# A change to a kernel

A Trainium2 kernel in raw Bass. Each change is traced through the code before it is run; then its result is given, and at the end why.

## The inputs

From the reference program:

~~~python
kernel_name = 'mk_gnn_resnorm_d4_gnn_r32_e9d445'
~~~

The reference program's inputs, by name, type and shape:

~~~text
x: float32 [50000, 128]
src: int32 [25000]
dst: int32 [25000]
edge_attr_64: float32 [25000, 64]
edge_weight: float32 [25000]
L0_gnn_W_fc: float32 [128, 128]
L0_gnn_w_attn: float32 [16]
L0_gnn_bias: float32 [128]
L1_gnn_W_src: float32 [128, 128]
L1_gnn_W_dst: float32 [128, 128]
L1_gnn_attn: float32 [8, 16]
L1_gnn_W_out: float32 [128, 128]
L1_gnn_b_out: float32 [128]
L1_gnn_gamma: float32 [128]
L1_gnn_beta: float32 [128]
L2_gnn_Ws: float32 [3, 128, 128]
L2_gnn_att_src: float32 [3, 128]
L2_gnn_att_dst: float32 [3, 128]
L2_gnn_bias: float32 [3, 128]
L3_gnn_W1: float32 [320, 256]
L3_gnn_b1: float32 [256]
L3_gnn_W2: float32 [256, 128]
L3_gnn_b2: float32 [128]
~~~

## The kernel

This version passes the check below. Parts that the changes do not touch are left out, as marked.

~~~python
import concourse.bass as bass
from concourse import mybir
from contextlib import ExitStack
fp32 = mybir.dt.float32
i32 = mybir.dt.int32
bf16 = mybir.dt.bfloat16
ALU = mybir.AluOpType
ACT = mybir.ActivationFunctionType
AX = mybir.AxisListType
P = 128
N_NODES = 50000
N_EDGES = 25000
D = 128
HEADS = 8
HD = D // HEADS
J = -(-N_EDGES // P)
SLOTS = P * J
ET = 4
EG = J // ET
NT = 8
NGRP = -(-N_NODES // (P * NT))
NPAD = NGRP * P * NT
TAIL = (N_NODES - (NGRP - 1) * P * NT) // NT
EXT = D + 2
ROWS = SLOTS + N_NODES
# ... lines 26 to 31 stand in the diff
    def __init__(self, eng, sem):
        self.base = sem.base if isinstance(sem, From) else 0
        self.sem = sem.sem if isinstance(sem, From) else sem
        self.eng, self.off, self.n = eng, self.base, 0
    def start(self, g, per, shift=0):
        self.off, self.n, self.per = g * per + (shift + self.base), 0, per
    def finish(self):
        assert self.n == self.per, (self.n, self.per)
    def inc(self, ins):
        self.n += 1
        ins.then_inc(self.sem, 1)
    def sync(self):
        hold(self.eng, self.sem, self.off + self.n)
    def fused(self):
        self.eng.wait_ge(self.sem, self.off + self.n)
    def link(self, ins):
        self.inc(ins)
        self.sync()
class From:
    def __init__(self, sem, base):
        self.sem, self.base = sem, base
def hold(eng, sem, value):
    if isinstance(sem, From):
        sem, value = sem.sem, value + sem.base
    eng.wait_ge(sem, value)
    if not isinstance(value, int):
        eng.nop(nofuse=True)
def load_store(load, store, eng):
    load(0, 0, 0, True)
    load(1, 1, 0, True)
    for g in range(2):
        store(g, g, 0, True)
        load(g + 2, g, 1, False)
    with eng.Fori(1, PAIRS - 1) as t:
        for b in range(2):
            store(t * 2 + b, b, t, False)
            load(t * 2 + b + 2, b, t + 1, False)
    store(EG - 3, 0, PAIRS - 1, False)
# ... lines 70 to 90 stand in the diff
    body(0, 0, 0, True)
    body(1, 1, 0, True)
    with eng.Fori(1, PAIRS) as t:
        body(t * 2, 0, t, False)
        body(t * 2 + 1, 1, t, False)
    body(EG - 1, 0, PAIRS, False)
def build(nc, x, src, dst, ew, ea, w0t, w_attn, bias0, w_src, w_dst, attn, w_out, b_out, gamma, beta,
          w2, a_src, a_dst, b2, w31, b31, w32, b32, out):
    ctx = ExitStack()
    with ctx:
        def sb(name, shape, dt=fp32):
            return ctx.enter_context(nc.sbuf_tensor(name, shape, dt))
        def sem(name):
            return ctx.enter_context(nc.semaphore(name))
        def two(name):
            return [sem(f"{name}{b}") for b in range(2)]
# ... lines 107 to 114 left out
        acc = dram("acc", (N_NODES + P, D))
# ... lines 116 to 125 left out
        cont = sb("cont", [P, J + 1])
# ... lines 127 to 139 left out
        gsrc = sb("gsrc", [P, J], i32)
# ... lines 141 to 146 left out
        cur2 = sb("cur2", [P, 2, ET], i32)
# ... lines 148 to 166 left out
        H = sb("H", [P, J, EXT])
        S = sb("S", [P, HEADS, J])
        F = sb("F", [P, HEADS, J])
        B = sb("B", [P, HEADS, J])
# ... lines 171 to 179 left out
        bufa = sb("bufa", [P, 2, NT, D])
        bufb = sb("bufb", [P, 2, NT, D])
        bufc = sb("bufc", [P, NT, D])
        bufd = sb("bufd", [P, NT, D])
# ... lines 184 to 187 left out
        w0a = bufd[:, 2, :]
# ... lines 189 to 191 left out
        srep = bufd[:, ET:2 * ET, :]
# ... lines 193 to 195 left out
        real = sb("real", [P, J])
        spare = sb("spare", [P, 1])
        spare_i = sb("spare_i", [P, 1], i32)
# ... lines 199 to 205 stand in the diff
        def dense_buf(n):
# ... lines 207 to 212 stand in the diff
        def bc(ap, n):
            return ap.unsqueeze(1).broadcast_to([P, n, D])
        def rows4(ap, g):
            return ap[0:SLOTS, :].rearrange("(p j) w -> p j w", p=P)[:, bass.ds(g * ET, ET), :]
        def node_rows(ap, g, off=0, parts=P):
            return ap[bass.ds(off + g * (P * NT), parts * NT), :].rearrange("(p r) w -> p r w", r=NT)
# ... lines 219 to 225 left out
        s_gmap = two("s_rows_looked_up")
        K6, K5 = range(6), range(5)
        s_ga = [two(f"s_gathered{k}_") for k in K6]
        s_idx = sem("s_indices_copied")
        at = [0]
        def idx(n):
            at[0] += n * EG
            return From(s_idx, at[0] - n * EG)
        gi0, s_scq, s_mapq, gi1, gi2, gi3, gi4, s_asq, gi5 = (idx(n) for n in (2, 2, 2, 2, 1, 1, 1, 1, 2))
# ... lines 235 to 238 left out
        s_he = [sem(f"s_h_kept{k}") for k in K5]
        s_sv = [sem(f"s_scored{k}") for k in (0, 1)]
        s_xst = two("s_x0dst_stored")
        s_sm = [sem(f"s_softmax{k}") for k in K5]
# ... lines 243 to 250 stand in the diff
        s_xo = [sem(f"s_slot_out{k}") for k in K5]
        s_sg = {k: sem(f"s_slot_sigmoid{k}") for k in (2, 3, 4)}
        s_ct = {k: sem(f"s_slot_turned{k}") for k in (1, 2, 3)}
# ... lines 254 to 256 left out
        s_wt, s_we, s_wm = sem("s_agg_turned"), sem("s_agg_T_kept"), sem("s_wout_product")
        s_rc = {k: sem(f"s_slot_rstd{k}") for k in (0, 1, 4)}
        s_rc2 = sem("s_slot_rstd_second")
        s_cs = [two(f"s_slots_stored{k}_") for k in K5]
        s_asc = two("s_acc_rows_scattered")
# ... lines 262 to 265 left out
        s_A = [sem(f"s_dense_A{n}") for n in range(5)]
        s_Bm = [sem(f"s_dense_B{m}") for m in range(3)]
        s_rd = [sem(f"s_dense_rstd{n}") for n in range(4)]
# ... lines 269 to 274 left out
        s_dx1 = two("s_x1_stored")
        s_dx3 = two("s_x3_stored")
        s_dt2 = [sem(f"s_t2_stored{m}") for m in range(3)]
        s_el = two("s_edge_attr_loaded")
        s_ma = sem("s_message_act")
# ... lines 280 to 294 stand in the diff
        DB = [1, 1, 2 + 2 * NT]
        mark = {}
        block = ctx.enter_context(nc.Block())
        N_LOADS = 26
        heads = [HEADS, HEADS, 1, 1, 1]
        @block.vector
        def _(dve):
            v = nc.vector
            c = Chain(dve, s_vset)
            for t, val in ((half, -0.5), (zero, 0.0), (one, 1.0)):
# ... lines 305 to 367 left out
            def spread(c, to, val, k_moved, sem_moved, name):
# ... lines 369 to 380 left out
            def stats(c, src_of, n, which, b):
                c.sync()
                for i in range(n):
                    c.inc(v.bn_stats(st[:, which, i, :], src_of(i)))
                c.sync()
                for i in range(n):
                    c.inc(v.bn_aggr(mvs[:, which, b, i, :], st[:, which, i, :]))
            def scale(c, src_of, dst_of, n, which, b):
                for i in range(n):
                    c.inc(v.tensor_scalar(dst_of(i), src_of(i), mvs[:, which, b, i, 0:1], rs[:, which, b, i:i + 1],
                                          ALU.subtract, ALU.mult))
            def softmax(k):
# ... lines 393 to 447 left out
                c.link(v.tensor_tensor(S[:, 0:nh, :], S[:, 0:nh, :], B[:, 0:nh, :], ALU.subtract))
                if k >= 2:
                    c.link(v.tensor_tensor(es[:], es[:], B[:, 0, :], ALU.subtract))
# ... lines 451 to 453 left out
                for h in hs:
                    c.inc(v.tensor_tensor_scan(F[:, h, :], cont[:, 0:J], S[:, h, :], 0.0, ALU.mult, ALU.add))
                c.sync()
                mark[f"sums{k}"] = c.n
# ... lines 458 to 485 stand in the diff
                c.link(v.tensor_copy(Cf[:, 0:D + nh], PS[0][:, 0:D + nh]))
                mark[f"cf{k}"] = c.n
# ... lines 488 to 498 left out
            def slot_update(k):
                def quad(t, b):
                    return t[:, b * ET:(b + 1) * ET, :]
                def aggregate(g, b, r, first):
                    c = Chain(dve, s_agg[k])
                    c.start(g, AGG[k])
                    hold(dve, s_cl[k][b], r * CLD[k] + CLD[k])
                    for i in range(ET):
                        hj = H[:, bass.ds(g * ET + i, 1), 0:D].rearrange("p a f -> p (a f)")
                        c.inc(v.scalar_tensor_tensor(hj, Cf[:, 0:D], firstm[:, bass.ds(g * ET + i, 1)], hj, ALU.mult, ALU.add))
                    c.sync()
                    if k >= 2:
                        for i in range(ET):
# ... lines 512 to 523 stand in the diff
                        c.inc(v.tensor_tensor(to, hg, B[:, 0, bass.ds(g * ET, ET)].unsqueeze(2).broadcast_to([P, ET, D]), ALU.mult))
                    else:
                        c.inc(v.tensor_tensor(to.rearrange("p j (h f) -> p j h f", f=HD),
                                              hg.rearrange("p j (h f) -> p j h f", f=HD),
                                              B[:, :, bass.ds(g * ET, ET)].rearrange("p h j -> p j h").unsqueeze(3).broadcast_to([P, ET, HEADS, HD]),
                                              ALU.mult))
                    if k == 0:
                        c.sync()
                        c.link(v.tensor_tensor(to, to, bufa[:, b, 0:ET, :], ALU.add))
                        c.inc(v.tensor_tensor(to, to, bc(bias_bc[:], ET), ALU.add))
                        stats(c, lambda i: bufc[:, b * ET + i, :], ET, 0, b)
# ... lines 535 to 582 left out
                def out2(g, b, r, first):
# ... lines 584 to 591 left out
                def y4(g, b, r, first):
# ... lines 593 to 598 left out
                    c.link(v.tensor_tensor(t, bufa[:, b, 0:ET, :], quad(bufd, b), ALU.add))
                    c.inc(v.tensor_tensor(t, t, bufa[:, b, ET:2 * ET, :], ALU.add))
                    stats(c, lambda i: bufb[:, b, ET + i, :], ET, 0, b)
                    c.finish()
                def out4(g, b, r, first):
                    c = Chain(dve, s_xo[4])
                    c.start(g, ET)
                    hold(dve, s_rc[4], g * 2 + 2)
                    hold(dve, s_y[4], g * (2 + 2 * ET) + 2 + 2 * ET)
                    stored_before(g, b, r, first)
                    scale(c, lambda i: bufb[:, b, ET + i, :], lambda i: bufb[:, b, i, :], ET, 0, b)
# ... lines 610 to 618 stand in the diff
                hold(dve, s_mm[0], g + 1)
                v.tensor_copy(S[:, :, bass.ds(g * ET, ET)].rearrange("p h j -> p j h"),
                              PS[6 + b][:, 0:ET * HEADS].rearrange("p (j h) -> p j h", h=HEADS)).then_inc(s_sv[0], 1)
            groups(dve, score0)
            scan_messages(0, softmax(0))
            slot_update(0)
            def dense_a1(g, b, r, first):
                c = Chain(dve, s_A[0])
                c.start(g, DA1)
                hold(dve, s_da_, g + 1)
                stats(c, lambda i: da[:, b, i, :], NT, 0, b)
# ... lines 630 to 667 left out
            def dense_b(m):
                def body(g, b, r, first):
                    c = Chain(dve, s_Bm[m])
                    c.start(g, DB[m])
                    hold(dve, s_dS[m], g * 3 + 3)
                    if m == 0:
                        hold(dve, s_A[3], g * DA4 + DA4)
                        if not first:
                            hold(dve, s_dN, g * NT - NT)
                    else:
                        hold(dve, s_Bm[m - 1], g * DB[m - 1] + DB[m - 1])
                    c.inc(v.tensor_tensor(dxm[:, b], dx2[:, b] if m == 0 else dxm[:, b], dsig[:, m], ALU.add))
                    if m == 2:
                        c.sync()
                        c.inc(v.tensor_tensor(dxm[:, b], dxm[:, b], dx2[:, b], ALU.add))
                        stats(c, lambda i: dxm[:, b, i, :], NT, 3, b)
                    c.finish()
# ... lines 685 to 703 left out
            def dedup(g, b, r, first):
# ... lines 705 to 720 left out
                c.link(v.tensor_tensor(cnt[:], cnt[:], real[:, bass.ds(g * ET, ET)], ALU.mult))
# ... lines 722 to 728 left out
                c.finish()
            groups(dve, dedup)
            dve.wait_ge(s_mv, EG * MV)
            def final_stats(g, b, r, first):
# ... lines 733 to 750 stand in the diff
            def move(to, of, sem_):
                a.activation(to, of, ACT.Copy).then_inc(sem_, 1)
            act.wait_ge(s_ld, 16 * N_LOADS)
            act.wait_ge(s_vset, 4)
            a.activation(lew[:], lew[:], ACT.Ln, bias=one[:, 0:1]).then_inc(s_aset, 1)
            def project(k):
                def body(g, b, r, first):
                    hold(act, s_tr[k], g + 1)
                    if not first:
                        hold(act, s_mm[k], g - 1)
                    move(bufT[:, b, 0:ET, :], PS[b][:, :].rearrange("p (j f) -> p j f", f=P), s_ev[k])
                    move(bufT[:, b, ET:2 * ET, :], PS[2 + b][:, :].rearrange("p (j f) -> p j f", f=P), s_ev[k])
                    hold(act, s_mm[k], g + 1)
                    move(H[:, bass.ds(g * ET, ET), 0:D], PS[4 + b][:, :].rearrange("p (j f) -> p j f", f=D), s_he[k])
                    if k == 1:
                        if not first:
                            hold(act, s_sv[1], g * 3 - 3)
                        a.activation(bufb[:, b, 0:ET, :], PS[6 + b][:, :].rearrange("p (j f) -> p j f", f=D),
                                     ACT.Copy, scale=0.2).then_inc(s_he[1], 1)
                groups(act, body)
            def exps(k):
                nh = heads[k]
                act.wait_ge(s_sm[k], mark[f"exp{k}"])
                a.activation(S[:, 0:nh, :], S[:, 0:nh, :], ACT.Exp).then_inc(s_exp, 1)
                if k >= 2:
                    a.activation(es[:], es[:], ACT.Exp).then_inc(s_exp, 1)
            def slot_update(k):
                if k == 0:
                    return
                def turn_agg(g, b, r, first):
                    hold(act, s_wt, g + 1)
                    if not first:
                        hold(act, s_wm, g)
                    move(bufT[:, 0, 0:ET, :], PS[0][:, :].rearrange("p (j f) -> p j f", f=P), s_we)
                def sigmoid(g, b, r, first):
# ... lines 786 to 793 stand in the diff
                        hold(act, s_cm[k], g)
                    move(bufT[:, 1, 0:ET, :], PS[1][:, :].rearrange("p (j f) -> p j f", f=P), s_ce[k])
                    hold(act, s_cm[k], g + 1)
# ... lines 797 to 802 left out
                    move(sdt[:, bass.ds(g * ET, 3), :], r3[:, :, D:EXT], s_cr[k])
                    move(sdt[:, bass.ds(g * ET + 3, 1), :], r4[:, :, D:EXT], s_cr[k])
# ... lines 805 to 808 left out
            def dense_m(m):
                banks = 5 if m == 0 else 2
                def body(g, b, r, first):
                    for q in range(2):
                        hold(act, s_dT[m], g * 2 + q + 1)
                        if q == 0 and not (isinstance(g, int) and g == 0):
                            hold(act, s_dM[m], g * 3)
                        move(dT[:, m, q * ET:(q + 1) * ET, :], PS[q][:, :].rearrange("p (j f) -> p j f", f=P), s_dE[m])
                    if not (isinstance(g, int) and g == 0):
                        hold(act, s_Bm[m], g * DB[m])
                        hold(act, s_dt2[m], g * 16)
                    for q, w in enumerate((3, 3, 2)):
                        hold(act, s_dM[m], g * 3 + q + 1)
                        a.activation(dsig[:, m, 3 * q:3 * q + w, :],
                                     PS[banks + q][:, 0:w * EXT].rearrange("p (j e) -> p j e", e=EXT)[:, :, 0:D],
                                     ACT.Sigmoid).then_inc(s_dS[m], 1)
                    for q, w in enumerate((3, 3, 2)):
                        move(trow[:, m, 3 * q:3 * q + w, :],
                             PS[banks + q][:, 0:w * EXT].rearrange("p (j e) -> p j e", e=EXT), s_dR[m])
                return body
            def dense_scale(g, b, r, first):
# ... lines 830 to 832 left out
                for i in range(NT):
                    a.activation(dx3[:, b, i, :], dxm[:, b, i, :], ACT.Identity, scale=rs[:, 3, b, i:i + 1],
                                 bias=nmr[:, b, i:i + 1]).then_inc(s_dN, 1)
            project(0)
            exps(0)
            act.wait_ge(s_agg[0], EG * AGG[0])
            skewed(act, [(dense_m(2), 3), (dense_m(0), 2), (dense_scale, 3), (dense_m(1), 2)])
            for q in range(2):
                act.wait_ge(s_cs[0][q], (PAIRS + 1 - q) * CST[0])
                act.wait_ge(s_dx1[q], (PAIRS + 1 - q) * 16)
                act.wait_ge(s_dx3[q], (PAIRS + 1 - q) * 32)
# ... lines 844 to 850 left out
            for k in (2, 3, 4):
                act.wait_ge(s_agg[k - 1], EG * AGG[k - 1])
# ... lines 853 to 858 left out
                for q in range(2):
                    act.wait_ge(s_cs[k - 1][q], (PAIRS + 1 - q) * CST[k - 1])
                slot_update(k)
            for q in range(2):
                act.wait_ge(s_cs[4][q], (PAIRS + 1 - q) * CST[4])
                act.wait_ge(s_asc[q], (PAIRS + 1 - q) * 64)
            def message(g, b, r, first):
# ... lines 866 to 870 left out
                for q in range(2):
                    a.activation(bufT[:, 1, q * ET:(q + 1) * ET, :], PS[4 + q][:, :].rearrange("p (j f) -> p j f", f=P),
                                 ACT.Relu, bias=b31c[:, q:q + 1]).then_inc(s_ma, 1)
                hold(act, s_mp, g * MP + 3)
                move(bufd[:, 0:ET, :], PS[6][:, :].rearrange("p (j f) -> p j f", f=D), s_ma)
                hold(act, s_mp, g * MP + 4)
                if not first:
# ... lines 878 to 883 stand in the diff
            def mm(to, w, m, start=True, stop=True):
                return t.matmul(to, w, m, start=start, stop=stop)
            pe.wait_ge(s_pset, 9)
            pe.wait_ge(s_vset, mark["rep"])
            t.transpose(PS[0][:, 0:P], bufc[:, 0, :], ident[:])
            t.transpose(PS[0][:, P:2 * P], bufc[:, 1, :], ident[:])
            for n in range(4):
                last = t.transpose(PS[1][0:8, n * P:(n + 1) * P], crep[:, n, :], ident[:])
            last.then_inc(s_eset, 1)
# ... lines 893 to 896 left out
            def project(k):
                def body(g, b, r, first):
                    hold(pe, s_ga[k][b], r * 128 + 128)
                    for i in range(ET):
                        t.transpose(PS[b][:, i * P:(i + 1) * P], bufa[:, b, i, :], ident[:])
                    for i in range(ET):
                        last = t.transpose(PS[2 + b][:, i * P:(i + 1) * P], bufa[:, b, ET + i, :], ident[:])
                    last.then_inc(s_tr[k], 1)
                    hold(pe, s_ev[k], g * 2 + 2)
                    if not first:
                        hold(pe, s_he[k], (g - 1) * (k + 1))
                        hold(pe, s_sv[k], g - 1 if k == 0 else g * 3 - 5)
                    for i in range(ET):
                        xs, xd = bufT[:, b, i, :], bufT[:, b, ET + i, :]
                        o = PS[4 + b][:, i * D:(i + 1) * D]
                        if k == 0:
                            e = PS[6 + b][:, i * HEADS:(i + 1) * HEADS]
                            mm(o, xs, w0[:, 0:D])
                            mm(e, xs, w0[:, D:D + HEADS], stop=False)
                            last = mm(e, xd, w0[:, D:D + HEADS], start=False)
                        else:
                            e = PS[6 + b][:, i * D:(i + 1) * D]
                            mm(o, xs, wsrc[:])
                            mm(e, xs, wsrc[:], stop=False)
                            last = mm(e, xd, wdst[:], start=False)
                    last.then_inc(s_mm[k], 1)
                groups(pe, body)
            def softmax(k):
                nh = heads[k]
# ... lines 926 to 928 left out
                for d in "fb":
                    pe.wait_ge(s_sm[k], mark[f"col{d}{k}"])
                    t.transpose(PS[0][0:nh, 0:P], colv[:, 0:nh], ident[:]).then_inc(s_moved, 1)
# ... lines 932 to 938 stand in the diff
                for i in range(n):
                    o = PS[to + i // 3][:, (i % 3) * EXT:(i % 3 + 1) * EXT]
                    mm(o, xT(i), wext[:, m, :], stop=False)
                    last = mm(o, ones3[:], b3[:, m, :], start=False)
                return last
            def slot_update(k):
                if k in (0, 4):
                    return
                def turn_agg(g, b, r, first):
                    hold(pe, s_agg[1], g * AGG[1] + AGG[1])
                    if not (isinstance(g, int) and g == 0):
                        hold(pe, s_we, g)
                    for i in range(ET):
                        last = t.transpose(PS[0][:, i * P:(i + 1) * P], bufc[:, b * ET + i, :], ident[:])
                    last.then_inc(s_wt, 1)
                def times_wout(g, b, r, first):
# ... lines 955 to 957 left out
                    for i in range(ET):
                        o = PS[2][:, i * D:(i + 1) * D]
                        mm(o, bufT[:, 0, i, :], wout[:], stop=False)
                        last = mm(o, ones3[:], b3[:, 3, 0:D], start=False)
                    last.then_inc(s_wm, 1)
                def turn_out(g, b, r, first):
# ... lines 964 to 966 left out
                    for i in range(ET):
                        last = t.transpose(PS[1][:, i * P:(i + 1) * P], bufb[:, b, i, :], ident[:])
                    last.then_inc(s_ct[k], 1)
# ... lines 970 to 978 left out
            def dense_m(m):
                banks = 5 if m == 0 else 2
                def body(g, b, r, first):
                    hold(pe, s_A[3] if m == 0 else s_Bm[m - 1], g * (DA4 if m == 0 else 1) + (DA4 if m == 0 else 1))
                    before = {0: (2, 1), 1: (0, 0), 2: (1, 0)}[m]
                    for q in range(2):
                        if m == 0:
                            if not (isinstance(g, int) and g == 0):
                                hold(pe, s_dE[2], g * 2 - 2 + q + 1)
                        elif m == 1:
                            hold(pe, s_dE[0], g * 2 + q + 1)
                        else:
                            if isinstance(g, int) and g == EG - 1:
                                hold(pe, s_dE[1], g * 2 + q + 1)
                            else:
                                hold(pe, s_dE[1], g * 2 + q + 1)
                        for i in range(ET):
                            xi = (dx2 if m == 0 else dxm)[:, b, q * ET + i, :]
                            last = t.transpose(PS[q][:, i * P:(i + 1) * P], xi, ident[:])
                        last.then_inc(s_dT[m], 1)
                    if m == 0:
                        if not (isinstance(g, int) and g == 0):
                            hold(pe, s_dR[0], g * 3)
                    elif m == 1:
                        if not (isinstance(g, int) and g == 0):
                            hold(pe, s_dR[2], g * 3)
                    else:
                        hold(pe, s_dR[1], g * 3 + 3)
                    for i in range(NT):
                        if i % ET == 0:
                            hold(pe, s_dE[m], g * 2 + i // ET + 1)
                        o = PS[banks + i // 3][:, (i % 3) * EXT:(i % 3 + 1) * EXT]
                        mm(o, dT[:, m, i, :], wext[:, m, :], stop=False)
                        last = mm(o, ones3[:], b3[:, m, :], start=False)
                        if i in (2, 5, 7):
                            last.then_inc(s_dM[m], 1)
# ... lines 1015 to 1030 left out
            def message(g, b, r, first):
# ... lines 1032 to 1034 left out
                for i in range(ET):
# ... lines 1036 to 1039 left out
                    last = t.transpose(PS[3][:, at], srep[:, i, :], ident[:])
                last.then_inc(s_mp, 1)
                hold(pe, s_ma, g * MA + 3)
                for q in range(2):
# ... lines 1044 to 1047 left out
                    last = mm(o, w31c[:, at], eaT, start=False)
                last.then_inc(s_mp, 1)
                hold(pe, s_ma, g * MA + 5)
                for i in range(ET):
# ... lines 1052 to 1054 left out
                    last = mm(o, ones3[:], b3[:, 4, 0:D], start=False)
                last.then_inc(s_mp, 1)
                hold(pe, s_ma, g * MA + 6)
                hold(pe, s_mv, g * MV + mark["same"])
                for i in range(ET):
                    last = mm(PS[7][:, i * D:(i + 1) * D], bufc[:, i, :], bufd[:, i, :])
                last.then_inc(s_mp, 1)
            groups(pe, message)
        @block.gpsimd
        def _(pool):
# ... lines 1065 to 1085 left out
            def fetch(table, idx, to, cur_, b, sem_):
# ... lines 1087 to 1090 left out
            def gather2(k, table, isrc, idst, free):
                def body(g, b, r, first):
                    c = Chain(pool, s_gi[k])
                    c.start(g, 2)
                    if not first:
                        hold(pool, s_ga[k][b], r * 128)
                        free(g, b, r)
                    c.inc(q.tensor_copy(cur[:, b, :], isrc[:, bass.ds(g * ET, ET)]))
                    c.inc(q.tensor_copy(cur2[:, b, :], idst[:, bass.ds(g * ET, ET)]))
                    c.sync()
                    fetch(table, None, lambda i: bufa[:, b, i, :], cur, b, s_ga[k][b])
                    fetch(table, None, lambda i: bufa[:, b, ET + i, :], cur2, b, s_ga[k][b])
# ... lines 1103 to 1108 left out
            for b in range(2):
                pool.wait_ge(s_ga[0][b], (PAIRS + 1 - b) * 128)
            def scatter_slots(g, b, r, first):
# ... lines 1112 to 1118 left out
                for i in range(ET):
                    q.indirect_dma_start(out=slot_of_node[:, :], out_offset=bass.IndirectOffsetOnAxis(ap=cur[:, b, i:i + 1], axis=0),
                                         in_=cur2[:, b, i:i + 1], in_offset=None, bounds_check=N_NODES - 1,
                                         oob_is_err=False).then_inc(s_scat[b], 16)
            groups(pool, scatter_slots)
            for b in range(2):
                pool.wait_ge(s_scat[b], (PAIRS + 1 - b) * 64)
            def look_up(g, b, r, first):
                c = Chain(pool, s_mapq)
                c.start(g, 2, -g if first else -2)
                if not first:
                    hold(pool, s_gmap[b], r * 64)
                    c.inc(q.tensor_copy(gsrc[:, bass.ds(g * ET - 2 * ET, ET)], cur2[:, b, :]))
# ... lines 1132 to 1155 stand in the diff
            def dense_a(g, b, r, first):
                hold(pool, s_dl[b], r * 16 + 16)
                if not first:
                    hold(pool, s_A[1], g * DA2 - DA2)
                q.tensor_tensor(da[:, b], dx[:, b], bc(bias_bc[:], NT), ALU.add).then_inc(s_da_, 1)
            def dense_t(g, b, r, first):
                hold(pool, s_A[1], g * DA2 + DA2)
                if not first:
                    hold(pool, s_A[2], g * DA3 - DA3)
                q.tensor_tensor(dt_[:, b], dx1[:, b], bc(bet_bc[:], NT), ALU.add).then_inc(s_dtt, 1)
# ... lines 1166 to 1172 stand in the diff
            stored(0)
            for b in range(2):
                pool.wait_ge(s_dx1[b], (PAIRS + 1 - b) * 16)
                pool.wait_ge(s_dx3[b], (PAIRS + 1 - b) * 32)
            for m in range(3):
                pool.wait_ge(s_dt2[m], EG * 16)
            groups(pool, gather2(1, t1[:, :], gsrc, gdst, lambda g, b, r: hold(pool, s_tr[1], g - 1)))
            for b in range(2):
                pool.wait_ge(s_ga[1][b], (PAIRS + 1 - b) * 128)
            skewed(pool, [(root(s_y[1], 1 + 2 * ET, s_rc[1], 0, ET), 0), (root(s_z, Z1, s_rc2, 1, ET), 0)])
            for k in (2, 3, 4):
# ... lines 1184 to 1193 left out
                for b in range(2):
                    pool.wait_ge(s_ga[k][b], (PAIRS + 1 - b) * 64)
# ... lines 1196 to 1209 left out
            skewed(pool, [(root(s_y[4], 2 + 2 * ET, s_rc[4], 0, ET), 0), (scatter_acc, 1)])
            for b in range(2):
                pool.wait_ge(s_asc[b], (PAIRS + 1 - b) * 64)
            stored(4)
            g2 = gather2(5, t3[:, :], gsrc, gdst, lambda g, b, r: hold(pool, s_mp, g * MP - 2 * MP + 1))
            def add(g, b, r, first):
                hold(pool, s_ma, g * MA + MA)
                hold(pool, s_mv, g * MV + mark["idx"])
                for i in range(ET):
                    q.indirect_dma_start(out=acc[:, :], out_offset=bass.IndirectOffsetOnAxis(ap=idx_add[:, b, i:i + 1], axis=0),
# ... lines 1220 to 1226 stand in the diff
            def load(to, of, slow=False):
                n_loads[0] += 1
                sp.dma_start(to, of, allow_slow_non_contiguous=slow).then_inc(s_ld, 16)
# ... lines 1230 to 1233 left out
            load(wa_bc[:], w_attn.unsqueeze(0).broadcast_to([P, HD]))
            load(bias_bc[:], bias0.unsqueeze(0).broadcast_to([P, D]))
# ... lines 1236 to 1258 left out
            sp.dma_start(acc[N_NODES:N_NODES + P, :], ident[:]).then_inc(s_accp, 16)
            def keep_dst(g, b, r, first):
                hold(sp, s_ga[0][b], r * 128 + 128)
                sp.dma_start(rows4(x0_dst, g), bufa[:, b, ET:2 * ET, :]).then_inc(s_xst[b], 16)
            groups(sp, keep_dst)
            def all_of(pair, per):
                for b in range(2):
                    sp.wait_ge(pair[b], (PAIRS + 1 - b) * per)
            def slots(k):
                def load_(g, b, r, first):
                    if not first:
# ... lines 1270 to 1276 stand in the diff
                    if k == 4:
                        get(bufa[:, b, ET:2 * ET, :], x2s[0])
                def store(g, b, r, first):
                    hold(sp, s_xo[k], g * XO[k] + XO[k])
                    sp.dma_start(rows4([t1, x2s[0], x2s[1], x2s[2], t3][k], g), bufb[:, b, 0:ET, :]).then_inc(s_cs[k][b], 16)
                    if k in (1, 2, 3):
                        hold(sp, s_cr[k], g * 4 + 4)
                        sp.dma_start(rows4(t2[k - 1], g), trow[:, b, 0:ET, :]).then_inc(s_cs[k][b], 16)
                skewed(sp, [(load_, 0), (store, [2, 4, 3, 3, 3][k])])
# ... lines 1286 to 1289 left out
            sp.wait_ge(s_agg[0], EG * AGG[0])
            def dense_load(g, b, r, first):
                parts = TAIL if isinstance(g, int) and g == EG - 1 else P
                if not first:
                    hold(sp, s_da_, g - 1)
                sp.dma_start(dx[0:parts, b, :, :], node_rows(x, g, 0, parts)).then_inc(s_dl[b], 16)
            def parts_of(g):
                return TAIL if isinstance(g, int) and g == EG - 1 else P
            def store_x1(g, b, r, first):
                n = parts_of(g)
                hold(sp, s_A[1], g * DA2 + DA2)
                sp.dma_start(node_rows(t1, g, SLOTS, n), dx1[0:n, b, :, :]).then_inc(s_dx1[b], 16)
            def store_rows(m):
                def body(g, b, r, first):
                    n = parts_of(g)
                    hold(sp, s_dR[m], g * 3 + 3)
                    sp.dma_start(node_rows(t2[m], g, SLOTS, n), trow[0:n, m, :, :]).then_inc(s_dt2[m], 16)
                return body
            def store_x3(g, b, r, first):
                n = parts_of(g)
                hold(sp, s_dN, g * NT + NT)
                sp.dma_start(node_rows(t3, g, SLOTS, n), dx3[0:n, b, :, :]).then_inc(s_dx3[b], 16)
                sp.dma_start(node_rows(acc, g, 0, n), dx3[0:n, b, :, :]).then_inc(s_dx3[b], 16)
# ... lines 1313 to 1316 left out
            for k in (2, 3, 4):
                all_of(s_cs[k - 1], CST[k - 1])
# ... lines 1319 to 1321 left out
            def edge_attr(g, b, r, first):
                if not first:
                    hold(sp, s_mp, g * MP - 2 * MP + 1)
                sp.dma_start(eab[:, b, :, :], rows4(ea, g)).then_inc(s_el[b], 16)
            groups(sp, edge_attr)
# ... lines 1327 to 1342 stand in the diff
    import concourse.bacc as bacc
    from concourse.bass_utils import run_bass_kernel_spmd
    def slots(name, fill):
# ... lines 1346 to 1383 left out
~~~

## The check

Each version is built for the chip and then run in the instruction-level simulator with its race detector on. The run must end, and the outputs must be finite and agree with the reference within bounds. A version can fail by a data race, a semaphore race, a deadlock, NaN or inf, wrong values, a read of memory that it has not written, or a refusal by the build. The simulator fills memory that was never written with NaN and refuses most reads of bytes that still belong to an earlier tile.

## Change 1, to the kernel above

~~~diff
--- before.py
+++ after.py
@@ -26,6 +26,7 @@
 SKIP = 60000
 BIG = 1.0e38
 LN_EPS = 1e-5
+SCAN = HEADS + D
 assert EG == NGRP and EG % 2 == 1
 PAIRS = EG // 2
 class Chain:
@@ -70,21 +71,22 @@
     load(EG - 1, 0, PAIRS, False)
     store(EG - 2, 1, PAIRS - 1, False)
     store(EG - 1, 0, PAIRS, False)
-def skewed(eng, parts):
+def skewed(eng, parts, n=2):
     top = max(lag for _, lag in parts)
-    start = (top + 3) // 2 * 2
+    start = -(-(top + n) // n) * n
+    assert EG % n == 1
     def one(s):
         for part, lag in parts:
             g = s - lag
             if 0 <= g < EG:
-                part(g, g % 2, g // 2, g < 2)
+                part(g, g % n, g // n, g < n)
     for s in range(start):
         one(s)
-    with eng.Fori(start // 2, PAIRS) as t:
-        for q in range(2):
+    with eng.Fori(start // n, EG // n) as t:
+        for q in range(n):
             for part, lag in parts:
-                b = (q - lag) % 2
-                part(t * 2 + (q - lag), b, t + (q - lag - b) // 2, False)
+                b = (q - lag) % n
+                part(t * n + (q - lag), b, t + (q - lag - b) // n, False)
     for s in range(EG - 1, EG + top):
         one(s)
 def groups(eng, body):
@@ -199,7 +201,7 @@
         st = sb("st", [P, 4, NT, 6])
         mvs = sb("mvs", [P, 4, 2, NT, 2])
         rs = sb("rs", [P, 4, 2, NT])
-        nmr = sb("nmr", [P, 2, NT])
+        nmr = sb("nmr", [P, 4, NT])
         half = sb("half", [P, NT])
         Hflat = H[:, :, :].rearrange("p j e -> p (j e)")
         n_dense = [0]
@@ -207,6 +209,8 @@
             at = n_dense[0]
             n_dense[0] += n * NT * D
             return Hflat[:, at:at + n * NT * D].rearrange("p (b r f) -> p b r f", b=n, f=D)
+        fx, fy = (Hflat[:, n * 4 * NT * D:(n + 1) * 4 * NT * D].rearrange("p (b r f) -> p b r f", b=4, f=D)
+                  for n in range(2))
         dx, da, dx1, dy, dt_, dx2, dxm, dx3 = (dense_buf(n) for n in (2, 2, 2, 1, 2, 2, 2, 2))
         dsig, dT = dense_buf(3), dense_buf(3)
         PS = [ctx.enter_context(nc.psum_tensor(f"ps{i}", [P, 512], fp32)) for i in range(8)]
@@ -243,8 +247,10 @@
         s_moved, s_exp, s_scan = sem("s_softmax_moved"), sem("s_softmax_exp"), sem("s_scanned")
         s_smp = [From(s_moved, n) for n in (0, 5, 10, 16, 22)]
         s_sme = [From(s_exp, n) for n in (0, 1, 2, 4, 6)]
-        s_b = [From(s_scan, k * (EG * (ET + 1) - 1)) for k in K5]
-        s_cl = [two(f"s_slots_loaded{k}_") for k in K5]
+        s_b = [From(s_scan, k * SCAN) for k in K5]
+        CLD = [16, 16, 32, 32, 48]
+        s_slots_in = two("s_slots_loaded")
+        s_cl = [[From(s_slots_in[b], (PAIRS + 1 - b) * sum(CLD[:k])) for b in range(2)] for k in K5]
         s_agg = [sem(f"s_aggregated{k}") for k in K5]
         s_y = {k: sem(f"s_slot_y{k}") for k in (1, 4)}
         s_z = sem("s_slot_z")
@@ -280,15 +286,14 @@
         s_mp = sem("s_message_pe")
         s_mv = sem("s_message_dve")
         s_add = sem("s_messages_added")
-        s_fl = two("s_final_loaded")
-        s_fs = two("s_final_stored")
+        s_fl = [sem(f"s_final_loaded{b}") for b in range(4)]
+        s_fs = [sem(f"s_final_stored{b}") for b in range(4)]
         s_fv = sem("s_final_dve")
         s_fv2 = sem("s_final_out")
         s_fr = sem("s_final_rstd")
-        CLD = [16, 16, 32, 32, 48]
         CST = [16, 32, 32, 32, 16]
         MA, MP, MV = 7, 4, 13
-        AGG = [4 + 1 + 2 + 2 * ET, 5, 9, 9, 9]
+        AGG = [4 + 1 + 2 + 2 * ET, ET + 1, 2 * ET, 2 * ET, 2 * ET]
         XO = [ET, ET, 1, 1, ET]
         Z1 = 1 + ET + 2 + 2 * ET
         DA1, DA2, DA3, DA4 = 2 * NT, 1 + NT + 2 * NT, NT + 2 + 2 * NT, NT
@@ -458,28 +463,18 @@
                 return c
             def scan_messages(k, cs):
                 c = Chain(dve, s_b[k])
-                def body(g, first):
-                    c.start(g, ET + 1, 0 if first else -1)
-                    hg = H[:, bass.ds(g * ET, ET), 0:D]
-                    if heads[k] == 1:
-                        wv = S[:, 0, bass.ds(g * ET, ET)].unsqueeze(2).broadcast_to([P, ET, D])
-                        c.inc(v.tensor_tensor(hg, hg, wv, ALU.mult))
-                    else:
-                        hv = hg.rearrange("p j (h f) -> p j h f", f=HD)
-                        wv = S[:, :, bass.ds(g * ET, ET)].rearrange("p h j -> p j h").unsqueeze(3).broadcast_to(
-                            [P, ET, HEADS, HD])
-                        c.inc(v.tensor_tensor(hv, hv, wv, ALU.mult))
-                    for i in range(1 if first else 0, ET):
-                        c.fused()
-                        c.inc(v.scalar_tensor_tensor(H[:, bass.ds(g * ET + i, 1), 0:D], H[:, bass.ds(g * ET + i - 1, 1), 0:D],
-                                                     cont[:, bass.ds(g * ET + i, 1)], H[:, bass.ds(g * ET + i, 1), 0:D],
-                                                     ALU.mult, ALU.add))
                 if k < 2:
                     dve.wait_ge(s_he[k], EG * (k + 1))
-                body(0, True)
-                with dve.Fori(1, EG) as g:
-                    body(g, False)
-                hold(dve, s_b[k], EG * (ET + 1) - 1)
+                cols_of = [H[:, :, h * HD:(h + 1) * HD] for h in range(HEADS)]
+                for h, hv in enumerate(cols_of):
+                    w = S[:, h % heads[k], :].unsqueeze(2).broadcast_to([P, J, HD])
+                    c.inc(v.tensor_tensor(hv, hv, w, ALU.mult))
+                c.sync()
+                with dve.Fori(0, HD) as f8:
+                    for f in range(HEADS):
+                        hf = H[:, :, bass.ds(f8 * HEADS + f, 1)].rearrange("p j f -> p (j f)")
+                        v.tensor_tensor_scan(hf, cont[:, 0:J], hf, 0.0, ALU.mult, ALU.add).then_inc(s_scan, 1)
+                hold(dve, s_b[k], SCAN)
                 c = cs
                 nh = heads[k]
                 hold(dve, s_smp[k], (5 if k < 2 else 6))
@@ -512,12 +507,10 @@
                             hj = H[:, bass.ds(g * ET + i, 1), 0:D].rearrange("p a f -> p (a f)")
                             c.inc(v.scalar_tensor_tensor(hj, gbuf[:, b, i, 0:D], es[:, bass.ds(g * ET + i, 1)], hj,
                                                          ALU.mult, ALU.add))
-                        c.sync()
-                    if not first and k >= 1:
-                        if k == 1:
-                            hold(dve, s_wt, g - 1)
-                        else:
-                            hold(dve, s_sg[k], g - 1)
+                        c.finish()
+                        return
+                    if not first and k == 1:
+                        hold(dve, s_wt, g - 1)
                     hg = H[:, bass.ds(g * ET, ET), 0:D]
                     to = quad(bufc, b)
                     if heads[k] == 1:
@@ -610,9 +603,9 @@
                     c.finish()
                 skewed(dve, {0: [(aggregate, 0), (out0, 1)],
                              1: [(y1, 1), (out1, 2), (aggregate, 0), (z1, 1)],
-                             2: [(aggregate, 0), (out2, 1)],
-                             3: [(aggregate, 0), (out2, 1)],
-                             4: [(aggregate, 0), (out4, 2), (y4, 1)]}[k])
+                             2: [(out2, 1), (aggregate, 0)],
+                             3: [(out2, 1), (aggregate, 0)],
+                             4: [(y4, 1), (out4, 2), (aggregate, 0)]}[k])
                 dve.wait_ge(s_agg[k], EG * AGG[k])
                 dve.wait_ge(s_xo[k], EG * XO[k])
             def score0(g, b, r, first):
@@ -733,18 +726,9 @@
                 c = Chain(dve, s_fv)
                 c.start(g, 2 * NT)
                 hold(dve, s_fl[b], r * 16 + 16)
-                stats(c, lambda i: bufa[:, b, i, :], NT, 0, b)
+                stats(c, lambda i: fx[:, b, i, :], NT, b, 0)
                 c.finish()
-            def final_scale(g, b, r, first):
-                c = Chain(dve, s_fv2)
-                c.start(g, NT)
-                hold(dve, s_fr, g * 2 + 2)
-                hold(dve, s_fv, g * 2 * NT + 2 * NT)
-                if not first:
-                    hold(dve, s_fs[b], r * 16)
-                scale(c, lambda i: bufa[:, b, i, :], lambda i: bufb[:, b, i, :], NT, 0, b)
-                c.finish()
-            skewed(dve, [(final_stats, 0), (final_scale, 1)])
+            skewed(dve, [(final_stats, 0)], 4)
         @block.scalar
         def _(act):
             a = nc.scalar
@@ -786,8 +770,11 @@
                     hold(act, s_agg[k], g * AGG[k] + AGG[k])
                     if not first:
                         hold(act, s_y[4] if k == 4 else s_xo[k], (g - 1) * ((2 + 2 * ET) if k == 4 else 1))
-                    a.activation(bufd[:, b * ET:(b + 1) * ET, :], bufc[:, b * ET:(b + 1) * ET, :],
-                                 ACT.Sigmoid).then_inc(s_sg[k], 1)
+                    for i in range(ET):
+                        last = a.activation(bufd[:, b * ET + i, :],
+                                            H[:, bass.ds(g * ET + i, 1), 0:D].rearrange("p a f -> p (a f)"),
+                                            ACT.Sigmoid, scale=B[:, 0, bass.ds(g * ET + i, 1)])
+                    last.then_inc(s_sg[k], 1)
                 def keep_rows(g, b, r, first):
                     hold(act, s_ct[k], g + 1)
                     if not first:
@@ -878,6 +865,15 @@
                     hold(act, s_add, g * 64 - 64)
                 move(bufb[:, b, 0:ET, :], PS[7][:, :].rearrange("p (j f) -> p j f", f=D), s_ma)
             groups(act, message)
+            def final_scale(g, b, r, first):
+                hold(act, s_fr, g * 4 + 4)
+                if not first:
+                    hold(act, s_fs[b], r * 16)
+                for i in range(NT):
+                    last = a.activation(fy[:, b, i, :], fx[:, b, i, :], ACT.Identity, scale=rs[:, b, 0, i:i + 1],
+                                        bias=nmr[:, b, i:i + 1])
+                last.then_inc(s_fv2, 1)
+            skewed(act, [(final_scale, 0)], 4)
         @block.tensor
         def _(pe):
             t = nc.tensor
@@ -932,7 +928,7 @@
                     pe.wait_ge(s_sm[k], mark[f"row{d}{k}"])
                     t.transpose(PS[1][:, 0:nh], rowc[0:nh, :], ident[0:nh, 0:nh]).then_inc(s_moved, 1)
                 pe.wait_ge(s_sm[k], mark[f"sums{k}"])
-                hold(pe, s_b[k], EG * (ET + 1) - 1)
+                hold(pe, s_b[k], SCAN)
                 mm(PS[0][:, 0:D], left[:], H[:, J - 1, 0:D])
                 mm(PS[0][:, D:D + nh], left[:], F[:, 0:nh, J - 1]).then_inc(s_moved, 1)
             def ext(m, to, xT, n):
@@ -1132,24 +1128,19 @@
                 c.inc(q.tensor_copy(cur[:, b, :], src_i[:, bass.ds(g * ET, ET)]))
                 c.sync()
                 fetch(slot_of_node[:, :], None, lambda i: cur2[:, b, i:i + 1], cur, b, s_gmap[b])
-            groups(pool, look_up)
-            for g in (EG - 2, EG - 1):
-                b = g % 2
-                pool.wait_ge(s_gmap[b], (PAIRS + 1 - b) * 64)
-                q.tensor_copy(gsrc[:, g * ET:(g + 1) * ET], cur2[:, b, :]).then_inc(s_idx, 1)
-            hold(pool, s_mapq, 2 * EG)
             def root(ready, count, out_sem, which, n, with_mean=False):
                 per = 4 if with_mean else 2
                 def body(g, b, r, first):
                     c = Chain(pool, out_sem)
                     c.start(g, per)
+                    w, u = (b, 0) if which is None else (which, b)
                     hold(pool, ready, g * count + count)
-                    c.link(q.tensor_scalar(rs[:, which, b, 0:n], mvs[:, which, b, 0:n, 1], LN_EPS, None, ALU.add))
-                    c.inc(q.tensor_tensor(rs[:, which, b, 0:n], rs[:, which, b, 0:n], half[:, 0:n], ALU.pow))
+                    c.link(q.tensor_scalar(rs[:, w, u, 0:n], mvs[:, w, u, 0:n, 1], LN_EPS, None, ALU.add))
+                    c.inc(q.tensor_tensor(rs[:, w, u, 0:n], rs[:, w, u, 0:n], half[:, 0:n], ALU.pow))
                     if with_mean:
-                        c.inc(q.tensor_scalar(nmr[:, b, 0:n], mvs[:, which, b, 0:n, 0], -1.0, None, ALU.mult))
+                        c.inc(q.tensor_scalar(nmr[:, b, 0:n], mvs[:, w, u, 0:n, 0], -1.0, None, ALU.mult))
                         c.sync()
-                        c.inc(q.tensor_tensor(nmr[:, b, 0:n], nmr[:, b, 0:n], rs[:, which, b, 0:n], ALU.mult))
+                        c.inc(q.tensor_tensor(nmr[:, b, 0:n], nmr[:, b, 0:n], rs[:, w, u, 0:n], ALU.mult))
                     c.finish()
                 return body
             groups(pool, root(s_agg[0], AGG[0], s_rc[0], 0, ET))
@@ -1166,7 +1157,12 @@
             pool.wait_ge(s_agg[0], EG * AGG[0])
             skewed(pool, [(root(s_A[1], DA2, s_rd[1], 1, NT), 2), (root(s_Bm[2], DB[2], s_rd[3], 3, NT, True), 4),
                           (dense_t, 2), (root(s_A[2], DA3, s_rd[2], 2, NT), 2),
-                          (root(s_A[0], DA1, s_rd[0], 0, NT), 1), (dense_a, 0)])
+                          (root(s_A[0], DA1, s_rd[0], 0, NT), 1), (dense_a, 0), (look_up, 0)])
+            for g in (EG - 2, EG - 1):
+                b = g % 2
+                pool.wait_ge(s_gmap[b], (PAIRS + 1 - b) * 64)
+                q.tensor_copy(gsrc[:, g * ET:(g + 1) * ET], cur2[:, b, :]).then_inc(s_idx, 1)
+            hold(pool, s_mapq, 2 * EG)
             def stored(k):
                 for b in range(2):
                     pool.wait_ge(s_cs[k][b], (PAIRS + 1 - b) * CST[k])
@@ -1220,7 +1216,7 @@
                                          in_=bufb[:, b, i, :], in_offset=None, compute_op=ALU.add).then_inc(s_add, 16)
                     hold(pool, s_add, g * 64 + i * 16 + 16)
             load_store(g2, add, pool)
-            groups(pool, root(s_fv, 2 * NT, s_fr, 0, NT))
+            skewed(pool, [(root(s_fv, 2 * NT, s_fr, None, NT, True), 0)], 4)
         @block.sync
         def _(sp):
             n_loads = [0]
@@ -1270,7 +1266,7 @@
                         hold(sp, *[(s_agg[0], (g - 1) * AGG[0]), (s_z, (g - 1) * Z1), (s_xo[2], g - 1), (s_xo[3], g - 1),
                                    (s_y[4], (g - 1) * (2 + 2 * ET))][k])
                     def get(to, of):
-                        sp.dma_start(to, rows4(of, g)).then_inc(s_cl[k][b], 16)
+                        sp.dma_start(to, rows4(of, g)).then_inc(s_slots_in[b], 16)
                     get(bufa[:, b, 0:ET, :], [x0_dst, t1, x2s[0], x2s[1], x2s[2]][k])
                     if k >= 2:
                         get(gbuf[:, b, :, :], t2[k - 2])
@@ -1327,16 +1323,17 @@
             sp.wait_ge(s_add, EG * 64)
             sp.wait_ge(s_mp, EG * MP)
             def final_load(g, b, r, first):
-                parts = TAIL if isinstance(g, int) and g == EG - 1 else P
+                n = parts_of(g)
                 if not first:
-                    hold(sp, s_fv2, g * NT - NT)
-                sp.dma_start(bufa[0:parts, b, :, :], node_rows(acc, g, 0, parts)).then_inc(s_fl[b], 16)
+                    hold(sp, s_fv2, g - 3)
+                sp.dma_start(fx[0:n, b, :, :], node_rows(acc, g, 0, n)).then_inc(s_fl[b], 16)
             def final_store(g, b, r, first):
-                parts = TAIL if isinstance(g, int) and g == EG - 1 else P
-                hold(sp, s_fv2, g * NT + NT)
-                sp.dma_start(node_rows(out, g, 0, parts), bufb[0:parts, b, :, :]).then_inc(s_fs[b], 16)
-            load_store(final_load, final_store, sp)
-            all_of(s_fs, 16)
+                n = parts_of(g)
+                hold(sp, s_fv2, g + 1)
+                sp.dma_start(node_rows(out, g, 0, n), fy[0:n, b, :, :]).then_inc(s_fs[b], 16)
+            skewed(sp, [(final_load, 0), (final_store, 2)], 4)
+            for b in range(4):
+                sp.wait_ge(s_fs[b], (EG // 4 + (b == 0)) * 16)
             all_of(s_el, 16)
 def kernel(**inputs):
     import numpy as np
~~~

### Trace

1. Hunks in order.
- `SCAN = HEADS + D` is 136.
- `skewed` gains a ring size `n`.
- `nmr` grows to `[P, 4, NT]`.
- `fx`, `fy` are new views of H.
- `s_b` bases become `k * SCAN`. `s_cl` becomes offsets into two semaphores, and `CLD` moves up.
- `s_fl`, `s_fs` become four each. `AGG` becomes 5 for k=1 and 8 for k≥2.
- `scan_messages` uses whole-column multiplies and scans.
- `aggregate` for k≥2 ends before the B product.
- DVE part order changes for k = 2, 3, 4.
- The final scale moves from DVE to ACT, with ring 4.
- `sigmoid` reads H with scale B.
- PE waits `SCAN`.
- `look_up` moves into the dense skew.
- `root` gets `which is None`.
- SP final load and store use ring 4 over `fx`/`fy`.

2. Constants: J = 196, EG = 49, PAIRS = 24, TAIL = 848/8 = 106. In `skewed` with n=2, tops 0,1,2,3,4 give starts 2,4,4,6,6, equal to the old formula. With n=4, top 0 gives 4 and top 2 gives 8. `Fori(start // n, EG // n)` covers s = 4..47 or 8..47, then `range(EG - 1, EG + top)` starts at 48. No trip is lost or doubled. In the loop g ≥ start − top ≥ n, so `first=False` is right. For q=0, lag=2, n=4: b=2, r = t−1, g = 4t−2, consistent.

3. Does the new scan compute the same recurrence? Old: `H[i] = H[i-1]*cont[i] + H[i]`, from i=1. New: `v.tensor_tensor_scan(hf, cont[:, 0:J], hf, 0.0, ALU.mult, ALU.add)`, the form already used for F. At i=0 the state is 0·cont+H[0] = H[0]. Columns f8·8+f run 0..127, each once. The weight `S[:, h % heads[k], :]` is head h for 8 heads and row 0 for one head. Multiply shapes are [P,196,16] on all three operands.

4. Counts on `s_scan`: 8 multiplies, then 16·8 = 128 scans, 136 in all. `c.sync()` without `start` waits base+8, because `off = self.base`, so every column is multiplied before any scan. DVE and PE then wait base+136 through `hold`, which adds the base. Layer 1 starts at 136, the value layer 0 ends on. Both agree.

5. Can unsynchronised scans collide? Each writes its own column, stride 130 elements, and only `cont` is shared, read only. Each scan writes a position it has just read. The step 130 fits 16 bits. `rearrange("p j f -> p (j f)")` merges a count-1 last dimension into j; the view is expressible as [130,196]. Whether the builder merges a trailing unit dimension is not visible; the printed code merges only a leading one. That remains a small build risk.

6. Shared load semaphores: `From(s_slots_in[b], (PAIRS + 1 - b) * sum(CLD[:k]))`. Slot 0 has 25 groups and slot 1 has 24, so the layer 2 base for slot 0 is 25·32 = 800, equal to 25·(16+16). Can a layer k+1 load satisfy a layer k wait? For k≥1, `all_of(s_cs[k - 1], CST[k - 1])` precedes `slots(k)` for k = 2..4, and a store follows its aggregate. From layer 0 to 1, SP passes `sp.wait_ge(s_agg[0], EG * AGG[0])`, which means every layer 0 wait has already been met. Inside a layer, load g for k=2 waits `s_xo[2]` ≥ g−1, meaning group g−2 has been consumed. No foreign increment can fill a count.

7. `aggregate` for k≥2: four Cf adds, sync, four gbuf adds, `c.finish()` at 8 = 2·ET. `sigmoid` waits g·8+8. For k=1 it is 4+1 = 5. The removed `hold(dve, s_sg[k], g - 1)` guarded bufc, which this branch no longer writes. The bodies of `out2` and part of `y4` are left out; printed y4 reads bufa and `quad(bufd, b)`, not bufc.

8. `sigmoid` now computes Sigmoid(B·H) per row, the same value. H rows of group g get no later write within the layer. Scale `B[:, 0, bass.ds(..., 1)]` is [P,1] in SBUF, legal as a per-partition pointer. Who overwrites B or H next? DVE ends the layer on `dve.wait_ge(s_xo[k], EG * XO[k])`, which follows all sigmoids, so the next softmax is ordered. The next H gather needs rows stored by this layer; its waits (1184 to 1193) are left out, so that one rests on data need.

9. Only the last of four sigmoids increments. Is `s_sg` enough for the first three? The Trainium skill's page "PSUM — Partial Sum Buffer" gives ScalarE a strict FIFO queue, and "ScalarE: Activation LUTs" has successive ACTIVATEs overlap by only about 93 ns; FIFO issue with equal-length rows finishes in order. The same holds for the eight rows of `final_scale`. This is an inference about completion, and it carries residual risk.

10. New DVE order for k=2: out2(g−1), then aggregate(g). out2(g−1) needs sigmoid(g−1), which needs aggregate(g−1), done the step before. If `stored_before` waits for store g−3, SP issues that in its step g after load(g), which needs out2(g−2). No cycle. For k=4: y4(s−1), out4(s−2), aggregate(s). out4(s−2) needs root(s−2) from y4(s−2), a step earlier. y4(s−1) overwrites bufb and mvs of the slot that out4(s−3) read; between them lies aggregate(s−1) with its `c.sync()`. Load(s) needs y4(s−2). This drains.

11. `look_up` moved. Its increments of `s_idx` are 1+1+47·2, plus the two final copies: 98 = 2·EG, meeting `hold(pool, s_mapq, 2 * EG)`. Nothing else printed in the dense skew increments `s_idx`, and `cur`, `cur2` are untouched there. The first printed reader of gsrc is `gather2(1, t1...)`, after that hold. It waits only on its own DMAs and its own copies, so it adds no cycle. Readers in left-out lines cannot be checked.

12. Final phase space: fx is 0..4095 and fy 4096..8191 of Hflat's 25480 elements. SP waits `s_add` and `s_mp` totals first, and messages follow layer 4, so H readers are finished. Load g≥4 waits `s_fv2` ≥ g−3, meaning scale(g−4) is done; that scale waited `s_fr`, after `s_fv`. Hence fx, mvs[b], rs[b] and nmr[b] are free together. At g=4: load needs s_fv2=1; stats waits s_fl[0] ≥ 32; root waits s_fv ≥ 80; scale waits s_fr ≥ 20 and s_fs[0] ≥ 16, which store(0) gives. At g=48, 106 partitions load; the rest hold group 44's values, written.

13. `root` with mean increments four times, matching `per = 4`; the mean product syncs before reading rs. nmr = −mean·rstd, so Identity(scale=rs, bias=nmr) equals the old subtract-multiply. SP order is load(s), store(s−2): load(s) needs scale(s−4), which needs store(s−8). The end wait 12+(b==0) sums to 49 stores. No hang.

14. Every count and lifetime followed closes. The riskiest new access is final loads landing on H-backed `fx`, closed by `hold(sp, s_fv2, g - 3)` and the preceding `s_add` wait. Remaining doubt lies in the unit-dimension merge, last-only ACT increments and left-out readers. The forecast is a pass.

Verdict before the run: it passes the check (chance of passing: 80 in 100).

### Result

The version passed the check.

## Why change 1 passed

A near version failed with a semaphore race:

~~~text
SemaphoreRace: DVE (I-4510) waits for semaphore $249 s_final_loaded0 >= 16, which can be met by SP (I-11975) (incremented it to 16) and also by SP (I-11977) (incremented it to 32): on hardware the wait may pass after either.
~~~

From that version to this one (the hunks that bear on the fault; 2 others are left out):

~~~diff
--- before.py
+++ after.py
@@ -285,10 +287,9 @@
         s_mv = sem("s_message_dve")
         s_add = sem("s_messages_added")
-        s_fl = two("s_final_loaded")
-        s_fs = two("s_final_stored")
+        s_fl = [sem(f"s_final_loaded{b}") for b in range(4)]
+        s_fs = [sem(f"s_final_stored{b}") for b in range(4)]
         s_fv = sem("s_final_dve")
         s_fv2 = sem("s_final_out")
         s_fr = sem("s_final_rstd")
-        CLD = [16, 16, 32, 32, 48]
         CST = [16, 32, 32, 32, 16]
         MA, MP, MV = 7, 4, 13
@@ -725,5 +726,5 @@
                 c = Chain(dve, s_fv)
                 c.start(g, 2 * NT)
-                hold(dve, s_fl[b % 2], r * 32 + 16 + b // 2 * 16)
+                hold(dve, s_fl[b], r * 16 + 16)
                 stats(c, lambda i: fx[:, b, i, :], NT, b, 0)
                 c.finish()
@@ -868,5 +869,5 @@
                 hold(act, s_fr, g * 4 + 4)
                 if not first:
-                    hold(act, s_fs[b % 2], r * 32 - 16 + b // 2 * 16)
+                    hold(act, s_fs[b], r * 16)
                 for i in range(NT):
                     last = a.activation(fy[:, b, i, :], fx[:, b, i, :], ACT.Identity, scale=rs[:, b, 0, i:i + 1],
@@ -1326,11 +1327,12 @@
                 if not first:
                     hold(sp, s_fv2, g - 3)
-                sp.dma_start(fx[0:n, b, :, :], node_rows(acc, g, 0, n)).then_inc(s_fl[b % 2], 16)
+                sp.dma_start(fx[0:n, b, :, :], node_rows(acc, g, 0, n)).then_inc(s_fl[b], 16)
             def final_store(g, b, r, first):
                 n = parts_of(g)
                 hold(sp, s_fv2, g + 1)
-                sp.dma_start(node_rows(out, g, 0, n), fy[0:n, b, :, :]).then_inc(s_fs[b % 2], 16)
+                sp.dma_start(node_rows(out, g, 0, n), fy[0:n, b, :, :]).then_inc(s_fs[b], 16)
             skewed(sp, [(final_load, 0), (final_store, 2)], 4)
-            all_of(s_fs, 16)
+            for b in range(4):
+                sp.wait_ge(s_fs[b], (EG // 4 + (b == 0)) * 16)
             all_of(s_el, 16)
 def kernel(**inputs):
~~~

The weakest place is the final phase. `if not first` skips the wait of `final_load` for groups 0 to 3, and `final_store` lags by two steps, so SP issues the loads of groups 0, 1 and 2 before its first wait in this phase, the one in store(0).

In the near version both group 0 and group 2 incremented `s_fl[b % 2]`, semaphore 0, with nothing ordering their completions. DVE's wait for 16 could then be met by either load. That is the message: DVE (I-4510) waits on `s_final_loaded0 >= 16`, which SP (I-11975) or SP (I-11977) can meet. The message names the pair.

This version gives each slot its own semaphore, `s_fl[b]`, and waits `r * 16 + 16`. Its next user is group g+4. That load waits `hold(sp, s_fv2, g - 3)`, so scale(g) has completed; scale(g) followed root(g) on `s_fr`, root followed stats(g) on `s_fv`, and stats had waited for load(g). At most one load per semaphore is therefore in flight.

`s_fs[b]` works alike: scale(g) waits for store(g-4) before store(g) can be issued. The shared `s_fs[b % 2]` was not reported.

The message shows the fault; the rule stands in the Trainium skill's DMA page, "DMA: Bandwidth & Descriptors": one semaphore per in-flight slot, not one per stream. A chip run of either version is not run.

The trace in hindsight. The forecast was right. Step 12 decided it: at g=4 the load needs `s_fv2` 1, stats `s_fl[0]` 32, root `s_fv` 80, and scale `s_fr` 20 with `s_fs[0]` 16; all recount. It showed slot reuse was ordered but did not ask whether two loads could feed one semaphore, the question it settled for the slot loads in step 6. The pass settles that the build accepts step 5's trailing-unit merge and that the checker accepts step 9's last-only increments, not the chip. Step 8's next H gather and step 11's later readers rested on left-out lines, as did step 10's `stored_before`.

To carry over. When a DMA ring is deepened, give each in-flight slot its own completion semaphore, and trace that the slot's next DMA is ordered after the wait on the previous one, or after the previous one's increments.
